# Rescheduling the bitonic edge sort so that one half runs ahead of the other, with looser in-row waits and one pooling semaphore folded into another

A Trainium2 kernel in raw Bass, reviewed for correctness before it was run.

## The reference

~~~python
import numpy as np
import jax
import jax.numpy as jnp
def _softmax(x, axis=-1):
    return jax.nn.softmax(x, axis=axis)
def _gelu(x):
    return jax.nn.gelu(x, approximate=True)
def _silu(x):
    return jax.nn.silu(x)
def _sigmoid(x):
    return jax.nn.sigmoid(x)
def _layernorm(x, axis=-1, eps=1e-05):
    m = jnp.mean(x, axis=axis, keepdims=True)
    v = jnp.var(x, axis=axis, keepdims=True)
    return (x - m) / jnp.sqrt(v + eps)
def _scatter_add(tgt, idx, src, axis=0):
    return tgt.at[idx].add(src)
def _segment_sum(src, seg, n):
    return jax.ops.segment_sum(src, seg, n)
kernel_name = 'mk_audio_tower_d1_tok_audfeat256_r4_2c658f'
def setup_inputs(seed: int=0):
    np.random.seed(seed)
    _w = jnp.asarray
    def _rec_inputs():
        import jax
        import jax.numpy as jnp
        _rk = jax.random.key(seed)
        x = -0.000154596 + 0.999967 * jax.random.normal(jax.random.fold_in(_rk, 1), (128, 256, 64), jnp.float32)
        return x
    x = _rec_inputs()
    def _L0_tok_setup():
        import jax, jax.numpy as jnp
        import numpy as np
        N, L, F = (32, 4096, 64)
        POOL = 4
        key = jax.random.key(seed)
        k1, k2 = jax.random.split(key)
        x = jax.random.normal(k1, (N, L, F), dtype=jnp.float32)
        W = jax.random.normal(k2, (F, F), dtype=jnp.float32) * (1.0 / np.sqrt(F))
        return {'x': x, 'W': W, 'pool_size': POOL}
    _L0_tok_all = _L0_tok_setup()
    _L0_tok_in = {k: v for k, v in _L0_tok_all.items() if k in ('W',)}
    del _L0_tok_all
    def _L0_attn_setup():
        import jax, jax.numpy as jnp
        import numpy as np
        F = 64
        key = jax.random.key(seed)
        ks = jax.random.split(key, 6)
        s = 1.0 / np.sqrt(F)
        x = jax.random.normal(ks[0], (16, 256, F), dtype=jnp.float32)
        W_alpha = jax.random.uniform(ks[1], (F, F), minval=-s, maxval=s, dtype=jnp.float32)
        W_beta = jax.random.uniform(ks[2], (F, F), minval=-s, maxval=s, dtype=jnp.float32)
        W_unary = jax.random.uniform(ks[3], (F, F), minval=-s, maxval=s, dtype=jnp.float32)
        b_unary = jax.random.uniform(ks[4], (F,), minval=-s, maxval=s, dtype=jnp.float32)
        W_r = jax.random.uniform(ks[5], (F, F), minval=-s, maxval=s, dtype=jnp.float32)
        return {'x': x, 'W_alpha': W_alpha, 'W_beta': W_beta, 'W_unary': W_unary, 'b_unary': b_unary, 'W_r': W_r}
    _L0_attn_all = _L0_attn_setup()
    _L0_attn_in = {k: v for k, v in _L0_attn_all.items() if k in ('W_alpha', 'W_beta', 'W_unary', 'b_unary', 'W_r')}
    del _L0_attn_all
    def _L0_ffn_setup():
        import jax, jax.numpy as jnp
        import numpy as np
        B, N, D = (16, 1024, 64)
        NUM_EXPERTS, TOP_K, HEADS = (4, 2, 4)
        N_EDGES = 262144
        LN_EPS = 1e-05
        def _layernorm(x, g, b):
            mu = x.mean(-1, keepdims=True)
            var = ((x - mu) ** 2).mean(-1, keepdims=True)
            return (x - mu) * jax.lax.rsqrt(var + LN_EPS) * g + b
        def _forward(x, edge_index, W_gat, att_src, att_dst, b_gat, ln_gamma, ln_beta, W1, b1, W2, b2):
            Bc, Nc, Dc = x.shape
            M = Bc * Nc
            x_flat = x.reshape(M, Dc)
            h = (x_flat @ W_gat).reshape(M, HEADS, NUM_EXPERTS)
            loops = jnp.arange(M, dtype=edge_index.dtype)
            src = jnp.concatenate([edge_index[0], loops])
            dst = jnp.concatenate([edge_index[1], loops])
            a_src = (h * att_src).sum(-1)
            a_dst = (h * att_dst).sum(-1)
            e = jax.nn.leaky_relu(a_src[src] + a_dst[dst], negative_slope=0.2)
            e_max = jax.ops.segment_max(e, dst, num_segments=M)
            ee = jnp.exp(e - e_max[dst])
            denom = jax.ops.segment_sum(ee, dst, num_segments=M)
            alpha = ee / (denom[dst] + 1e-16)
            msg = h[src] * alpha[:, :, None]
            agg = jax.ops.segment_sum(msg, dst, num_segments=M).reshape(M, HEADS * NUM_EXPERTS) + b_gat
            scores = _layernorm(agg, ln_gamma, ln_beta).reshape(M, HEADS, NUM_EXPERTS).mean(1)
            scores = scores.reshape(Bc, Nc, NUM_EXPERTS)
            topk_s, topk_i = jax.lax.top_k(scores, TOP_K)
            w = jax.nn.softmax(topk_s, axis=-1)
            out = jnp.zeros_like(x)
            for ei in range(NUM_EXPERTS):
                g = jnp.where(topk_i == ei, w, 0.0).sum(-1)
                hh = jax.nn.gelu(x @ W1[ei] + b1[ei], approximate=False)
                out = out + g[..., None] * (hh @ W2[ei] + b2[ei])
            return out
        key = jax.random.key(seed)
        ks = jax.random.split(key, 8)
        s = 0.05
        return {'x': jax.random.normal(ks[0], (B, N, D), jnp.float32), 'W_gat': jax.random.normal(ks[1], (D, HEADS * NUM_EXPERTS), jnp.float32) * s, 'att_src': jax.random.normal(ks[2], (HEADS, NUM_EXPERTS), jnp.float32) * s, 'att_dst': jax.random.normal(ks[3], (HEADS, NUM_EXPERTS), jnp.float32) * s, 'b_gat': jnp.zeros((HEADS * NUM_EXPERTS,), jnp.float32), 'ln_gamma': jnp.ones((HEADS * NUM_EXPERTS,), jnp.float32), 'ln_beta': jnp.zeros((HEADS * NUM_EXPERTS,), jnp.float32), 'W1': jax.random.normal(ks[4], (NUM_EXPERTS, D, 2 * D), jnp.float32) * s, 'b1': jnp.zeros((NUM_EXPERTS, 2 * D), jnp.float32), 'W2': jax.random.normal(ks[5], (NUM_EXPERTS, 2 * D, D), jnp.float32) * s, 'b2': jnp.zeros((NUM_EXPERTS, D), jnp.float32), 'edge_index': jax.random.randint(ks[6], (2, N_EDGES), 0, B * N, jnp.int32)}
    _L0_ffn_all = _L0_ffn_setup()
    _L0_ffn_in = {k: v for k, v in _L0_ffn_all.items() if k in ('W_gat', 'att_src', 'att_dst', 'b_gat', 'ln_gamma', 'ln_beta', 'W1', 'b1', 'W2', 'b2', 'edge_index')}
    del _L0_ffn_all
    return {'x': x, 'L0_tok_W': _L0_tok_in['W'], 'L0_attn_W_alpha': _L0_attn_in['W_alpha'], 'L0_attn_W_beta': _L0_attn_in['W_beta'], 'L0_attn_W_unary': _L0_attn_in['W_unary'], 'L0_attn_b_unary': _L0_attn_in['b_unary'], 'L0_attn_W_r': _L0_attn_in['W_r'], 'L0_ffn_W_gat': _L0_ffn_in['W_gat'], 'L0_ffn_att_src': _L0_ffn_in['att_src'], 'L0_ffn_att_dst': _L0_ffn_in['att_dst'], 'L0_ffn_b_gat': _L0_ffn_in['b_gat'], 'L0_ffn_ln_gamma': _L0_ffn_in['ln_gamma'], 'L0_ffn_ln_beta': _L0_ffn_in['ln_beta'], 'L0_ffn_W1': _L0_ffn_in['W1'], 'L0_ffn_b1': _L0_ffn_in['b1'], 'L0_ffn_W2': _L0_ffn_in['W2'], 'L0_ffn_b2': _L0_ffn_in['b2'], 'L0_ffn_edge_index': _L0_ffn_in['edge_index']}
def reference(x, L0_tok_W, L0_attn_W_alpha, L0_attn_W_beta, L0_attn_W_unary, L0_attn_b_unary, L0_attn_W_r, L0_ffn_W_gat, L0_ffn_att_src, L0_ffn_att_dst, L0_ffn_b_gat, L0_ffn_ln_gamma, L0_ffn_ln_beta, L0_ffn_W1, L0_ffn_b1, L0_ffn_W2, L0_ffn_b2, L0_ffn_edge_index):
    import jax
    import jax.numpy as jnp
    def _L0_tok_ref(x, W, pool_size):
        import jax, jax.numpy as jnp
        import numpy as np
        N, L, F = (32, 4096, 64)
        POOL = 4
        n, l, f = x.shape
        lc = l - l % pool_size
        xw = x[:, :lc, :].reshape(n, lc // pool_size, pool_size, f)
        raw = jnp.einsum('nlpf,fg->nlpg', xw, W)
        att = jax.nn.softmax(raw, axis=-2)
        return jnp.sum(xw * att, axis=-2)
    def _L0_attn_ref(x, W_alpha, W_beta, W_unary, b_unary, W_r):
        import jax, jax.numpy as jnp
        import numpy as np
        F = 64
        B, N, _ = x.shape
        alpha = jnp.einsum('bnf,gf->bng', x, W_alpha)
        beta = jnp.einsum('bnf,gf->bng', x, W_beta)
        unary = jnp.einsum('bnf,gf->bng', x, W_unary) + b_unary
        scores = jnp.einsum('bif,bjf->bij', alpha, beta)
        scores = scores * (1.0 - jnp.eye(N, dtype=x.dtype))
        att = jnp.einsum('bij,bjf->bif', scores, unary) / N
        out = jnp.einsum('bif,gf->big', att, W_r) + x
        return out
    def _L0_ffn_ref(x, W_gat, att_src, att_dst, b_gat, ln_gamma, ln_beta, W1, b1, W2, b2, edge_index):
        import jax, jax.numpy as jnp
        import numpy as np
        B, N, D = (16, 1024, 64)
        NUM_EXPERTS, TOP_K, HEADS = (4, 2, 4)
        N_EDGES = 262144
        LN_EPS = 1e-05
        def _layernorm(x, g, b):
            mu = x.mean(-1, keepdims=True)
            var = ((x - mu) ** 2).mean(-1, keepdims=True)
            return (x - mu) * jax.lax.rsqrt(var + LN_EPS) * g + b
        def _forward(x, edge_index, W_gat, att_src, att_dst, b_gat, ln_gamma, ln_beta, W1, b1, W2, b2):
            Bc, Nc, Dc = x.shape
            M = Bc * Nc
            x_flat = x.reshape(M, Dc)
            h = (x_flat @ W_gat).reshape(M, HEADS, NUM_EXPERTS)
            loops = jnp.arange(M, dtype=edge_index.dtype)
            src = jnp.concatenate([edge_index[0], loops])
            dst = jnp.concatenate([edge_index[1], loops])
            a_src = (h * att_src).sum(-1)
            a_dst = (h * att_dst).sum(-1)
            e = jax.nn.leaky_relu(a_src[src] + a_dst[dst], negative_slope=0.2)
            e_max = jax.ops.segment_max(e, dst, num_segments=M)
            ee = jnp.exp(e - e_max[dst])
            denom = jax.ops.segment_sum(ee, dst, num_segments=M)
            alpha = ee / (denom[dst] + 1e-16)
            msg = h[src] * alpha[:, :, None]
            agg = jax.ops.segment_sum(msg, dst, num_segments=M).reshape(M, HEADS * NUM_EXPERTS) + b_gat
            scores = _layernorm(agg, ln_gamma, ln_beta).reshape(M, HEADS, NUM_EXPERTS).mean(1)
            scores = scores.reshape(Bc, Nc, NUM_EXPERTS)
            topk_s, topk_i = jax.lax.top_k(scores, TOP_K)
            w = jax.nn.softmax(topk_s, axis=-1)
            out = jnp.zeros_like(x)
            for ei in range(NUM_EXPERTS):
                g = jnp.where(topk_i == ei, w, 0.0).sum(-1)
                hh = jax.nn.gelu(x @ W1[ei] + b1[ei], approximate=False)
                out = out + g[..., None] * (hh @ W2[ei] + b2[ei])
            return out
        return _forward(x, edge_index, W_gat, att_src, att_dst, b_gat, ln_gamma, ln_beta, W1, b1, W2, b2)
    h = _L0_tok_ref(x, L0_tok_W, 4)
    h = h + _L0_attn_ref(_layernorm(h, axis=-1), L0_attn_W_alpha, L0_attn_W_beta, L0_attn_W_unary, L0_attn_b_unary, L0_attn_W_r)
    h = h + _L0_ffn_ref(_layernorm(h, axis=-1), L0_ffn_W_gat, L0_ffn_att_src, L0_ffn_att_dst, L0_ffn_b_gat, L0_ffn_ln_gamma, L0_ffn_ln_beta, L0_ffn_W1, L0_ffn_b1, L0_ffn_W2, L0_ffn_b2, L0_ffn_edge_index)
    return h
_drawn_inputs = setup_inputs
def setup_inputs(seed=0):
    import zlib
    import numpy as np
    out = dict(_drawn_inputs(seed))
    spreads = {'L0_ffn_b_gat': (0.0, 2.0),
     'L0_ffn_ln_gamma': (1.0, 0.6),
     'L0_ffn_ln_beta': (0.0, 0.8),
     'L0_ffn_b1': (0.0, 0.649),
     'L0_ffn_b2': (0.0, 0.1)}
    factors = {'L0_attn_b_unary': 4.192,
     'L0_ffn_att_src': 64.0,
     'L0_ffn_att_dst': 183.183,
     'L0_ffn_W_gat': 4.577}
    for name, (base, spread) in spreads.items():
        noise = np.random.default_rng([zlib.crc32(name.encode()), seed]).standard_normal(out[name].shape)
        drawn = base * np.exp(spread * noise) if base else spread * noise
        out[name] = jnp.asarray(drawn.astype(out[name].dtype))
    for name, factor in factors.items():
        out[name] = (out[name] * factor).astype(out[name].dtype)
    return out
~~~

## The kernel before

This version passed the check below.

Parts that the change does not touch are left out, as marked.

~~~python
import numpy as np
from contextlib import ExitStack
import concourse.bass as bass
from concourse import mybir
F32 = mybir.dt.float32
I32 = mybir.dt.int32
BF16 = mybir.dt.bfloat16
ALU = mybir.AluOpType
ACT = mybir.ActivationFunctionType
AX = mybir.AxisListType
def audio_tower(nc, x, tok_w, w_alpha, w_beta, w_unary, b_unary, w_r, w_gat, att_src, att_dst,
                b_gat, ln_gamma, ln_beta, w1, b1, w2, b2, edges, out):
    P = 128
    B, L, F = x.shape
    POOL = 4
    SEQ = L // POOL
    M = B * SEQ
    TILES = M // P
    E = edges.shape[1]
    W = E // P
    HALF = W // 2
    NE, _, HID = w1.shape
    HEADS = att_src.shape[0]
    HC = HEADS * NE
    ROW = HC + HEADS
    EXT = HC + 2 * HEADS
    EPS = 1e-5
    BIG = 1e30
    SRC_BITS = M.bit_length() - 1
    NODE = 1 << (2 * SRC_BITS + 2)
    FAR = 1 << (2 * SRC_BITS + 1)
    LOG_W, LOG_E = W.bit_length() - 1, E.bit_length() - 1
    STEP = 128
    HEADS_N = E // STEP
    RANGE = M // P
    NS = RANGE + 1
    BLOCK_BIT = SRC_BITS + RANGE.bit_length() - 1
    WINDOW = 6
    C = 40
    HC2 = C // 2
    CHUNK = P * C
    MAX_CHUNKS = -(-E // CHUNK)
    ROOM = MAX_CHUNKS * CHUNK
    MAX_PASSES = -(-HEADS_N // WINDOW)
    PAD = 64
    OUTC = HEADS + HEADS + HC
    SUMS = HEADS + HC
    GA = 4
    FRAMES = 4
    GB = 4
    NB = TILES // GB
    GE = 8
    NG = TILES // GE
    sorted_rows = nc.dram_tensor("sorted_rows", (HEADS_N + 1, STEP), F32).ap()
    sorted_padded = nc.dram_tensor("sorted_padded", (PAD + ROOM + 2 * CHUNK,), F32).ap()
    table = nc.dram_tensor("table", (M, ROW), F32).ap()
    inject = nc.dram_tensor("inject", (E + M, HEADS), F32).ap()
    results = nc.dram_tensor("results", (ROOM, OUTC), F32).ap()
    with ExitStack() as ctx:
        def sb(name, shape, dt=F32):
            return ctx.enter_context(nc.sbuf_tensor(name, shape, dt))
        def sem(name):
            return ctx.enter_context(nc.semaphore(name))
        ident = sb("ident", [P, P])
        lane = sb("lane", [P, 1], I32)
        lane_bit = sb("lane_bit", [P, LOG_E - LOG_W + 1], I32)
        sign = sb("sign", [P, LOG_E - LOG_W + 1])
        turn = sb("turn", [P, LOG_E - LOG_W + 1])
        pair_mask = sb("pair_mask", [P, P])
        zeros = sb("zeros", [P, 528])
# ... lines 71 to 125 left out
        def carve(base, at, *shape, partitions=P):
# ... lines 127 to 129 left out
            if len(shape) > 1:
                ap = ap.rearrange(f"p ({' '.join(names)}) -> p {' '.join(names)}",
                                  **{n: s for n, s in zip(names[1:], shape[1:])})
            return ap, at + size
        def several(n, at, *shape, **kw):
            made = []
            for _ in range(n):
                a, at = carve(arena, at, *shape, **kw)
                made.append(a)
            return made, at
        x_t, after = several(3, 0, GB * P, partitions=F + 1)
        frames, at = several(FRAMES, after, GA, POOL * F)
# ... lines 142 to 194 left out
        HPP = HEADS_N // P
        head_i = sb("head_i", [P, HPP], I32)
        head_block = sb("head_block", [P, HPP])
        heads_under = [sb(f"heads_under{i}", [P, 2, 2, P + 1], BF16) for i in range(2)]
        SUMMED = HPP // 2 % 2
        ones_col = sb("ones_col", [P, 1], BF16)
        windows = [sort[0][:, i * WINDOW * STEP:(i + 1) * WINDOW * STEP] for i in range(2)]
        win_key = sort[1][:, 0:WINDOW * STEP].bitcast(I32)
        win_diff = sort[1][:, WINDOW * STEP:2 * WINDOW * STEP]
        win_node = sb("win_node", [P, WINDOW * STEP], BF16)
        less = [sort[i][:, 2 * WINDOW * STEP:5 * WINDOW * STEP // 2].bitcast(BF16) for i in range(2)]
        pt = [ctx.enter_context(nc.psum_tensor(f"pt{i}", [P, 1024], F32)) for i in range(4)]
        names = """weights_in edges_in frames_in0 frames_in1 frames_in2 frames_in3 lane_ready ident_ready mask_ready
            node_ready zeros_ready prep_pe prep_act prep_dve v_chain sorted_ops turned up_done down_done
            hi_ready frames_free frames_t_done frames_t_ready logits_done logits_free shifted pool_exp
            pool_steps pool_max pooled p_chain inverse norm_mean norm_centred norm_squared norm_var norm_sd norm_scale norm_done x_t_done x_t_ready t_done t_ready
            score_done score_ready score_masked att_done att_ready attn_added ext_x_done
            ext_x_ready ext_done ext_ready hidden_done hidden_ready expert_done expert_ready
            b2_in b2_split srt_out heads_split heads_counted sizes_ready win_idx0 win_idx1 win_in0 win_in1 w_chain0 w_chain1 sides_ready sides_turned far_row_ready table_out zero_out scatter_ready scattered
            keys_in keys_free inj_in inj_free idx_a idx_b rows_a_in rows_b_in rows_a_free rows_b_free
            e_chain h_copied tail_ready tail_t state_ready carry_t exp_go exp_done res_ready res_out
            ends_in0 ends_in1 ends_in2 clamped_in mg_go mg_exp f_chain var_go sd_ready gate_go gate_exp own_go own_exp gated last_gated
            y_done out_done pad_out results_zero held_pe held_pool""".split()
        S = {n: sem(n) for n in names}
        def hold(eng, name, value):
            eng.wait_ge(S[name], value)
            eng.sem_inc(S["held_" + ("pe" if eng is nc.tensor else "pool")], 1)
        class Counted:
            def __init__(self, eng, s, first=0):
# ... lines 224 to 232 left out
        IN_ROW = LOG_W - 1
        IN_ROW_OPS = 4 * IN_ROW * (IN_ROW + 1) // 2
        def level_start(k):
            ops, cur = IN_ROW_OPS, (IN_ROW * (IN_ROW + 1) // 2) % 2
            for j in range(LOG_W, k):
                if j == LOG_W:
                    ops += 2 + 4 * (LOG_W - 1)
                    cur = (cur + 1 + LOG_W) % 2
                else:
                    ops += 4 * (j - LOG_W) + 2 + 12 + 28
                    cur = (cur + j - LOG_W - 1 + 4 + 7) % 2
            return ops, cur
        def level_down(k):
            ops, cur = level_start(k)
            return ops + 4 * (k - LOG_W) + 2 + 12, (cur + k - LOG_W - 1 + 4) % 2
        SORT_OPS, SORT_END = level_start(LOG_E + 1)
        def half(buf, i):
            return sort[buf][:, i * HALF:(i + 1) * HALF]
        def pairs(ap, s):
            return ap.rearrange("p (a t s) -> p a t s", t=2, s=s)
        MEAN_STAGE, VAR_STAGE = 42, 49
        TURN_SLOT = 1
        none = range(0)
        FIRST_SLOTS = range(0, 5)
        ATTENTION = {12: (range(5, 7), range(7, 10)), 13: (range(10, 13), range(13, 16)), 14: (range(16, 19), none)}
        NORM_LEVEL = LOG_W + 3
        NODES = {15: (none, range(0, 4)), 16: (range(4, 9), none)}
        EXPERT = {16: (none, range(0, 2)), 17: (range(2, 5), range(5, 8)), 18: (range(8, 11), range(11, 14))}
        LAST_SLOTS = range(14, NE * NG + 1)
        N_WEIGHTS = 19 + 3 * NE
        PARTS = ((0, 12), (12, 24), (36, 28))
        GATHERS = HC2 * 16
        FIND_SLOT, COUNT_SLOT, ROWS_SLOT = LAST_SLOTS[8], LAST_SLOTS[15], LAST_SLOTS[9]
        @block.sync
        def _(sp):
# ... lines 268 to 270 left out
            n_w = 0
            for dst, src in (
                (tok_w2[0:F, 0:F], tok_w), (tok_w2[F:P, F:P], tok_w), (wa[:], w_alpha), (wb[:], w_beta),
                (wu[:, 0:F], w_unary), (wu[:, F:F + 1], b_unary.rearrange("(f a) -> f a", a=1)),
# ... lines 275 to 277 left out
            ):
                if n_w == 0:
                    sp.wait_ge(S["zeros_ready"], 2)
                sp.dma_start(dst, src).then_inc(S["weights_in"], 16)
                n_w += 1
            assert n_w == 10
            sp.dma_start(b2_row[:, 0, :], b2.rearrange("(a e) f -> a (e f)", a=1)).then_inc(S["b2_in"], 16)
            fr = x.rearrange("b (s w) f -> (b s) (w f)", w=POOL).rearrange("(t p) c -> p t c", p=P)
            with sp.Fori(0, TILES // GA // FRAMES) as k:
                for s in range(FRAMES):
                    i = FRAMES * k + s
                    sp.wait_ge(S["frames_free"], i + 1)
                    sp.dma_start(frames[s], fr[:, bass.ds(i * GA, GA), :])\
                      .then_inc(S[f"frames_in{s}"], 16)
            for dst, src in (
                (w1_s[:], w1.rearrange("e d f -> d e f")), (w2_s[:], w2.rearrange("e f d -> f e d")),
                *[(b1_s[:, e:e + 1], b1[e, :].rearrange("(f a) -> f a", a=1)) for e in range(NE)],
                (bg[:], b_gat.partition_broadcast(P)), (gamma[:], ln_gamma.partition_broadcast(P)),
                (beta[:], ln_beta.partition_broadcast(P)),
            ):
                sp.dma_start(dst, src).then_inc(S["weights_in"], 16)
            sp.wait_ge(S["b2_split"], 1)
            for i in range(3):
# ... lines 301 to 320 left out
            sp.dma_start(sorted_rows[HEADS_N:HEADS_N + 1, :], far_row[:]).then_inc(S["pad_out"], 16)
            sp.wait_ge(S["sorted_ops"], SORT_OPS)
            done = sort[SORT_END]
            sp.dma_start(sorted_rows[0:HEADS_N, :].rearrange("(p c) s -> p (c s)", p=P), done[:]).then_inc(S["srt_out"], 16)
# ... lines 325 to 364 left out
        def _(pool):
# ... lines 366 to 384 left out
            CHAIN = ch.n + 3
# ... lines 386 to 396 left out
            A_OPS = 3
            with pool.Fori(0, TILES // GA // FRAMES) as k:
                for s in range(FRAMES):
# ... lines 400 to 403 left out
                    mine = bass.ds(i * GA, GA)
                    pool.wait_ge(S["pool_exp"], i + 1)
                    ch.mark(g.tensor_tensor(tr[:, :, 0:2], lg[:, :, 0:2], lg[:, :, 2:4], ALU.add))
                    ch.link(g.tensor_tensor(fr, fr, lg, ALU.mult))
# ... lines 408 to 411 left out
                    pool.wait_ge(S["pooled"], 2 * i + 2)
                    pool.sem_inc(S["frames_free"], 1)
            def over(ap):
                return ap.unsqueeze(2).broadcast_to([P, TILES, F])
            def centre(n):
                pool.wait_ge(S["norm_mean"], n)
# ... lines 418 to 426 left out
            with pool.Fori(0, NB // 2) as k:
                for r in range(2):
                    n = 2 * k + r
                    hold(pool, "score_ready", n + 1)
                    g.tensor_tensor(score[r], score[r], pair_mask[:].unsqueeze(1).broadcast_to([P, GB, P]),
                                    ALU.mult).then_inc(S["score_masked"], 1)
# ... lines 433 to 435 left out
                    pool.wait_ge(S["p_chain"], CHAIN + 1 + n)
                    hold(pool, "att_ready", n + 1)
                    g.tensor_tensor(h[:, mine, :], h[:, mine, :], attended[r], ALU.add)\
                     .then_inc(S["attn_added"], 1)
# ... lines 440 to 445 left out
            for cls in range(2):
                passes = pool.value_load(sizes_i[0:1, cls:cls + 1], min_val=1, max_val=MAX_PASSES)
                with pool.Fori(0, passes) as r:
                    hold(pool, f"win_idx{cls}", r + 1)
                    for j in range(WINDOW):
                        g.indirect_dma_start(windows[cls][:, j * STEP:(j + 1) * STEP], None, sorted_rows,
                                             bass.IndirectOffsetOnAxis(ap=win_i[:, cls, j:j + 1], axis=0))\
                         .then_inc(S[f"win_in{cls}"], 16)
            def gather(k):
# ... lines 455 to 457 left out
                ):
                    hold(pool, ready, k + 1)
                    hold(pool, free, 2 * k + 2)
                    for c in range(HC2):
                        g.indirect_dma_start(rows[:, c, :], None, table,
# ... lines 463 to 473 left out
            with pool.Fori(1, chunks) as k:
                gather(k)
            hold(pool, "res_out", 16 * chunks + 16)
            for i, (first, n) in enumerate(PARTS):
                for t in range(first, first + n):
# ... lines 479 to 482 left out
        def _(act):
            a = nc.scalar
            def copy(dst, src, **kw):
                return a.activation(dst, src, ACT.Copy, **kw)
            act.wait_ge(S["prep_pe"], 1)
            copy(w_score[:], pt[0][0:F, 0:F]).then_inc(S["prep_act"], 1)
            copy(wr_t[:], pt[0][0:F, 128:128 + F]).then_inc(S["prep_act"], 1)
            copy(wg_t[:], pt[0][0:HC, 256:256 + F]).then_inc(S["prep_act"], 1)
            act.wait_ge(S["prep_pe"], 2)
            copy(w_value[:], pt[1][0:F + 1, 0:F], scale=1.0 / SEQ).then_inc(S["prep_act"], 1)
            copy(w_ext[:, HC:EXT], pt[1][0:F, 128:128 + 2 * HEADS]).then_inc(S["prep_act"], 1)
            with act.Fori(0, TILES // GA // 2) as k:
                for s in range(2):
                    i = 2 * k + s
                    act.wait_ge(S["frames_t_done"], i + 1)
                    copy(frames_t[s].rearrange("p a b -> p (a b)"), pt[2 * s][:]).then_inc(S["frames_t_ready"], 1)
                    lg = logits[s].rearrange("p a b c -> p (a b c)")
                    act.wait_ge(S["shifted"], i + 1)
                    a.activation(lg, lg, ACT.Exp).then_inc(S["pool_exp"], 1)
            act.wait_ge(S["pooled"], 2 * (TILES // GA))
            a.activation(square, xn[:], ACT.Ln).then_inc(S["inverse"], 1)
            act.wait_ge(S["inverse"], 1)
            a.activation(square, square, ACT.Exp, scale=-1.0).then_inc(S["inverse"], 1)
            def squares(n):
                act.wait_ge(S["norm_centred"], n)
                a.activation(square, xn[:], ACT.Square).then_inc(S["norm_squared"], 1)
            def root(n):
                act.wait_ge(S["norm_var"], n)
                a.activation(stat[:, 1], stat[:, 1], ACT.Sqrt).then_inc(S["norm_sd"], 1)
            squares(1)
            root(1)
            def turned(k):
                ops, cur = level_start(k)
                for i in range(2):
                    act.wait_ge(S["sorted_ops"], ops - 2 * (1 - i))
                    copy(half(1 - cur, i), half(cur, i), scale=turn[:, k - LOG_W:k - LOG_W + 1])\
                        .then_inc(S["turned"], 1)
            def attention_slot(j):
                if j < NB:
                    act.wait_ge(S["x_t_done"], j + 1)
                    copy(x_t[j % 3][0:F, :], pt[2][0:F, 0:GB * P]).then_inc(S["x_t_ready"], 1)
                if 0 <= j - 1 < NB:
                    n = j - 1
                    act.wait_ge(S["t_done"], n + 1)
                    copy(t_t[n % 2], pt[2][0:F, 512:512 + GB * P]).then_inc(S["t_ready"], 1)
                    copy(value[n % 3].rearrange("p a b -> p (a b)"), pt[3][:, 512:512 + GB * F])\
                        .then_inc(S["t_ready"], 1)
# ... lines 530 to 572 left out
            for j in FIRST_SLOTS:
                if j == TURN_SLOT:
                    turned(LOG_W)
                attention_slot(j)
            for k in range(LOG_W + 1, LOG_E + 1):
                turned(k)
                cur = level_start(k)[1]
                d = 2 ** (k - LOG_W - 1)
                n = k - LOG_W - 1
                for i in range(2):
                    act.wait_ge(S["up_done"], 2 * n + i + 1)
                    copy(pairs(half(1 - cur, i), d)[:, :, 1], pairs(pt[i][:], d)[:, :, 1])\
                        .then_inc(S["hi_ready"], 1)
                if k == NORM_LEVEL + 1:
                    root(2)
                beside(k, 0)
                cur = level_down(k)[1]
                for i in range(2):
                    act.wait_ge(S["down_done"], 2 * n + i + 1)
                    copy(pairs(half(cur, i), P // 2)[:, :, 1], pairs(pt[i][:], P // 2)[:, :, 1])\
                        .then_inc(S["hi_ready"], 1)
                if k == NORM_LEVEL:
                    squares(2)
                beside(k, 1)
            def copy_rows(k):
                for i, (rows, landed, free) in enumerate(((rows_a, "rows_a_in", "rows_a_free"),
# ... lines 599 to 602 left out
                    act.wait_ge(S["h_copied"], 2 * k + i + 1)
                    act.sem_inc(S[free], 1)
            for j in LAST_SLOTS:
                if j == ROWS_SLOT:
# ... lines 607 to 637 left out
        def _(pe):
# ... lines 639 to 643 left out
            t.transpose(pt[0][0:HC, 256:256 + F], w_ext[:, 0:HC], ident[0:F, 0:F]).then_inc(S["prep_pe"], 1)
            pe.wait_ge(S["prep_act"], 3)
            pe.wait_ge(S["prep_dve"], 1)
            t.matmul(pt[1][0:F + 1, 0:F], wu[:], wr_t[:], start=True, stop=True)
            t.matmul(pt[1][0:F, 128:128 + 2 * HEADS], wg_t[:], att_sel[:].rearrange("p a b -> p (a b)"),
                     start=True, stop=True).then_inc(S["prep_pe"], 1)
            pe.wait_ge(S["prep_act"], 5)
            with pe.Fori(0, TILES // GA // FRAMES) as k:
                for f in range(FRAMES):
                    i = FRAMES * k + f
                    s = f % 2
                    hold(pe, f"frames_in{f}", 16 * (k + 1))
                    hold(pe, "logits_free", i + 1)
                    for j in range(GA * POOL // 2):
                        ins = t.transpose(pt[2 * s][:, j * P:(j + 1) * P],
                                          frames[f][:, j // 2, (j % 2) * P:(j % 2 + 1) * P], ident[:])
                    ins.then_inc(S["frames_t_done"], 1)
                    hold(pe, "frames_t_ready", i + 1)
                    for j in range(GA * POOL // 2):
                        ins = t.matmul(pt[2 * s + 1][:, j * P:(j + 1) * P], frames_t[s][:, j, :], tok_w2[:],
                                       start=True, stop=True)
                    ins.then_inc(S["logits_done"], 1)
            def attention_slot(j):
                if j < NB:
                    if j >= 1:
# ... lines 669 to 695 left out
                if 0 <= j - 3 < NB:
                    n = j - 3
                    pe.wait_ge(S["score_masked"], n + 1)
                    pe.wait_ge(S["t_ready"], 2 * min(j, NB))
                    for i in range(GB):
                        ins = t.matmul(pt[3][:, 768 + i * F:768 + (i + 1) * F], score[n % 2][:, i, :],
# ... lines 702 to 722 left out
            def expert_slot(j):
                if j == 0:
                    pe.wait_ge(S["ext_x_ready"], NG)
                else:
                    pe.wait_ge(S["hidden_ready"], j)
                if j < NE * NG:
# ... lines 729 to 753 left out
                attention_slot(j)
            for k in range(LOG_W + 1, LOG_E + 1):
                cur = level_start(k)[1]
                for i in range(2):
                    pe.wait_ge(S["turned"], 2 * (k - LOG_W) + i + 1)
                    for b in range(HALF // P):
                        ins = t.transpose(pt[i][:, b * P:(b + 1) * P], half(1 - cur, i)[:, b * P:(b + 1) * P],
                                          ident[:])
                    ins.then_inc(S["up_done"], 1)
                beside(k, 0)
                ops, cur = level_down(k)
                for i in range(2):
                    pe.wait_ge(S["sorted_ops"], ops - 2 * (1 - i))
                    for b in range(HALF // P):
                        ins = t.transpose(pt[i][:, b * P:(b + 1) * P], half(cur, i)[:, b * P:(b + 1) * P],
                                          ident[:])
                    ins.then_inc(S["down_done"], 1)
                beside(k, 1)
            pe.wait_ge(S["heads_split"], 1)
            for cls in range(2):
                for i in range(2):
                    t.matmul(pt[0][:, cls:cls + 1], heads_under[i][:, SUMMED, cls, 0:P], ones_col[:],
                             start=(i == 0), stop=(i == 1))
            for i in range(2):
                ins = t.matmul(pt[0][0:1, 512:512 + 2 * (P + 1)], ones_col[:],
# ... lines 779 to 794 left out
            with pe.Fori(0, chunks) as k:
                for r, (n, state) in enumerate(((HEADS, state_d), (HEADS, state_m), (SUMS, state_s))):
                    hold(pe, "tail_ready", 3 * k + r + 1)
                    for j in range(2):
                        ins = t.transpose(pt[3][0:n, j * P:(j + 1) * P], tails[:, j, 0:n], ident[:])
                    ins.then_inc(S["tail_t"], 1)
                    hold(pe, "state_ready", 3 * k + r + 1)
                    t.transpose(pt[3][:, 512:512 + n], state[:, 0:P], ident[0:n, 0:n]).then_inc(S["carry_t"], 1)
        @block.vector
        def _(dve):
# ... lines 805 to 807 left out
            dve.wait_ge(S["lane_ready"], 1)
            for m in range(LOG_E - LOG_W + 1):
                last = v.tensor_scalar(lane_bit[:, m:m + 1], lane[:], m, 1, ALU.logical_shift_right,
                                       ALU.bitwise_and)
# ... lines 812 to 822 left out
            mark(v.tensor_scalar(dst_w, dst_w, SRC_BITS, NODE, ALU.logical_shift_left, ALU.bitwise_or))
            link(v.tensor_scalar(src_w, src_w, float(M - 1), 0.0, ALU.min, ALU.max))
            link(v.tensor_tensor(dst_w, dst_w, far_w, ALU.bitwise_or))
            link(v.tensor_tensor(dst_w, dst_w, src_w, ALU.bitwise_or))
# ... lines 827 to 843 left out
            ended = [0, 0]
            ops = 0
            def compare(halves, lo, hi, lesser, greater):
                nonlocal ops
                v.tensor_tensor(lesser, lo, hi, ALU.min).then_inc(S["sorted_ops"], 1)
                v.tensor_tensor(greater, lo, hi, ALU.max).then_inc(S["sorted_ops"], 1)
                ops += 2
                for i in halves:
                    ended[i] = ops
            def one_half(i, src, dst, d, hi=None):
                if ended[i]:
                    dve.wait_ge(S["sorted_ops"], ended[i])
                a, b = pairs(src, d), pairs(dst, d)
                compare((i,), a[:, :, 0], a[:, :, 1] if hi is None else pairs(hi, d)[:, :, 1],
                        b[:, :, 0], b[:, :, 1])
            def both_halves(cur, d):
                for i in range(2):
                    one_half(i, half(cur, i), half(1 - cur, i), d)
                return 1 - cur
            def across_halves(cur):
                dve.wait_ge(S["sorted_ops"], max(ended))
                compare((0, 1), half(cur, 0), half(cur, 1), half(1 - cur, 0), half(1 - cur, 1))
                return 1 - cur
            def shift_logits(i):
                s = i % 2
                lg = pt[2 * s + 1][:].rearrange("p (t w f) -> p t w f", w=POOL, f=F)
                most = tree[s][:, :, 2]
                dve.wait_ge(S["logits_done"], i + 1)
                if i >= 2:
                    dve.wait_ge(S["pooled"], 2 * (i - 1))
                v.tensor_reduce(most, lg.rearrange("p t w f -> p t f w"), AX.X, ALU.max).then_inc(S["pool_max"], 1)
                dve.wait_ge(S["pool_max"], i + 1)
                v.tensor_tensor(logits[s], lg, most.unsqueeze(2).broadcast_to([P, GA, POOL, F]), ALU.subtract)\
                 .then_inc(S["shifted"], 1)
                dve.wait_ge(S["shifted"], i + 1)
                dve.sem_inc(S["logits_free"], 1)
            def means(n):
                link(v.tensor_reduce(stat[:, 0], h[:], AX.X, ALU.add))
                v.tensor_scalar(stat[:, 0], stat[:, 0], 1.0 / F, None, ALU.mult).then_inc(S["norm_mean"], 1)
            def variances(n):
                dve.wait_ge(S["norm_squared"], n)
                link(v.tensor_reduce(stat[:, 1], square, AX.X, ALU.add))
                v.tensor_scalar(stat[:, 1], stat[:, 1], 1.0 / F, EPS, ALU.mult, ALU.add).then_inc(S["norm_var"], 1)
            def factors(n):
                dve.wait_ge(S["norm_sd"], n)
                v.reciprocal(stat[:, 1], stat[:, 1]).then_inc(S["norm_scale"], 1)
            dve.sem_inc(S["frames_free"], FRAMES)
            dve.sem_inc(S["logits_free"], 2)
            cur, stages = 0, 0
            for k in range(1, LOG_W):
                for j in range(k - 1, -1, -1):
                    if ops:
                        dve.wait_ge(S["sorted_ops"], ops)
                    a, b = (sort[s][:].rearrange("p (u r a t s) -> p u r a t s", r=2, a=2 ** (k - j - 1), t=2,
                                                 s=2 ** j) for s in (cur, 1 - cur))
                    for r in range(2):
                        compare((0, 1), a[:, :, r, :, 0], a[:, :, r, :, 1], b[:, :, r, :, r], b[:, :, r, :, 1 - r])
                    cur = 1 - cur
                    stages += 1
                    if stages % 2 == 0 and stages // 2 <= TILES // GA:
                        shift_logits(stages // 2 - 1)
                    if stages == MEAN_STAGE:
                        dve.wait_ge(S["inverse"], 3)
                        link(v.scalar_tensor_tensor(xn[:], xn[:], 2.0, square, ALU.subtract, ALU.mult))
                        link(v.scalar_tensor_tensor(h[:], h[:], -1.0, xn[:], ALU.mult, ALU.mult))
                        means(1)
                    if stages == VAR_STAGE:
                        variances(1)
                    if stages == VAR_STAGE + 1:
                        factors(1)
            cur = 1 - cur
            dve.wait_ge(S["turned"], 2)
            cur = across_halves(cur)
            for j in range(LOG_W - 2, -1, -1):
                cur = both_halves(cur, 2 ** j)
            assert (ops, cur) == level_start(LOG_W + 1)
            for k in range(LOG_W + 1, LOG_E + 1):
                n = k - LOG_W - 1
                for i in range(2):
                    dve.wait_ge(S["hi_ready"], 4 * n + i + 1)
                    one_half(i, pt[i][:], half(cur, i), 2 ** n, hi=half(1 - cur, i))
                if k == NORM_LEVEL + 1:
                    variances(2)
                for m in range(n - 1, -1, -1):
                    cur = both_halves(cur, 2 ** m)
                cur = across_halves(cur)
                if k == NORM_LEVEL + 1:
                    factors(2)
                for d in (4 * P, 2 * P, P):
                    cur = both_halves(cur, d)
                assert (ops, cur) == level_down(k)
                if k == NORM_LEVEL:
                    dve.wait_ge(S["attn_added"], NB)
                    means(2)
                for i in range(2):
                    dve.wait_ge(S["hi_ready"], 4 * n + i + 3)
                    one_half(i, pt[i][:], half(1 - cur, i), P // 2, hi=half(cur, i))
                cur = 1 - cur
                for m in range(5, -1, -1):
                    cur = both_halves(cur, 2 ** m)
            assert (ops, cur) == (SORT_OPS, SORT_END)
            heads = sort[SORT_END][:].rearrange("p (c s) -> p c s", s=STEP)[:, :, 0].bitcast(I32)
            dve.wait_ge(S["sorted_ops"], SORT_OPS)
            link(v.tensor_scalar(head_i[:], heads, BLOCK_BIT, None, ALU.logical_shift_right))
            link(v.tensor_copy(head_block[:], head_i[:]))
            flat_row = block_row[:].rearrange("p a b -> p (a b)")
            for c in range(HPP // 2):
                for i in range(2):
                    acc = heads_under[i][:].rearrange("p n a b -> p n (a b)")
                    if c >= 1:
                        dve.wait_ge(S["v_chain"], c1.n - 1)
                    mark(v.scalar_tensor_tensor(acc[:, (c + 1) % 2], flat_row, head_block[:, 2 * c + i:2 * c + i + 1],
                                                acc[:, c % 2], ALU.is_gt, ALU.add))
            dve.wait_ge(S["v_chain"], c1.n)
            dve.sem_inc(S["heads_split"], 1)
            dve.wait_ge(S["heads_counted"], 1)
            link(v.tensor_copy(under_row[:], pt[0][0:1, 512:512 + 2 * (P + 1)].rearrange("p (a b) -> p a b", a=2)))
# ... lines 961 to 979 left out
            def window_rows(ch, cls):
                ch.link(v.tensor_scalar(under[:, 0:WINDOW], win_row[:, cls], float(HEADS_N), None, ALU.min))
                ch.link(v.tensor_copy(win_i[:, cls], under[:, 0:WINDOW]))
                dve.sem_inc(S[f"win_idx{cls}"], 1)
                ch.link(v.tensor_scalar(win_row[:, cls], win_row[:, cls], float(WINDOW), None, ALU.add))
            window_rows(c1, 0)
            window_rows(c1, 1)
            def words_under(cls):
                passes = dve.value_load(sizes_i[0:1, cls:cls + 1], min_val=1, max_val=MAX_PASSES)
                OPS = NS + 7
                with dve.Fori(0, passes) as r:
# ... lines 991 to 994 left out
                    cw.link(v.tensor_scalar(win_diff, win_key, first_key[:, cls:cls + 1], -1.0, ALU.subtract, ALU.max))
                    cw.link(v.tensor_scalar(win_node[:], win_diff, float(RANGE + 1), None, ALU.min))
                    for t in range(NS):
                        if t >= 2:
# ... lines 999 to 1009 left out
            def sources(ch, idx, first, ready):
                ch.mark(v.tensor_scalar(idx[:], keys[:, 1 + first:1 + first + HC2], M - 1, None, ALU.bitwise_and))
                dve.wait_ge(ch.s, ch.first + ch.n)
                dve.sem_inc(S[ready], 1)
            segments(c1)
            sources(c1, src_a, 0, "idx_a")
            sources(c1, src_b, HC2, "idx_b")
            dve.sem_inc(S["keys_free"], 1)
            dve.sem_inc(S["rows_a_free"], 2)
            dve.sem_inc(S["rows_b_free"], 2)
            words_under(0)
            start, end, some, far = (sides[:, i, 0] for i in range(4))
# ... lines 1022 to 1043 left out
            link(v.tensor_scalar(has[:, 1], count[:, 1], 0.0, None, ALU.is_gt))
            dve.sem_inc(S["inj_free"], 1)
            dve.sem_inc(S["exp_go"], 3)
            dve.sem_inc(S["res_out"], 16)
            chunks = dve.value_load(sizes_i[0:1, 2:3], min_val=2, max_val=MAX_CHUNKS)
            EDGE_OPS = 89
            with dve.Fori(0, chunks) as k:
# ... lines 1051 to 1059 left out
                SUM, TOP = (ALU.mult, ALU.add), (ALU.add, ALU.max)
                ch.link(v.tensor_copy(same[:], same_next[:]))
                ch.mark(v.tensor_scalar(fence[:], same[:], 1.0, BIG, ALU.subtract, ALU.mult))
                ch.mark(v.tensor_reduce(lasts[:], same[:], AX.X, ALU.min))
                dve.wait_ge(S["keys_in"], 16 * (k + 2))
                segments(ch)
                def arrived(i, rows, landed, free, idx, ready):
                    dve.wait_ge(S[landed], GATHERS * (k + 1))
                    sources(ch, idx, i * HC2, ready)
                    ch.link(v.tensor_copy(a_s[:, :, i * HC2:(i + 1) * HC2],
                                          rows[:, :, HC:ROW].rearrange("p c o -> p o c")))
                    dve.sem_inc(S[free], 1)
                arrived(0, rows_a, "rows_a_in", "rows_a_free", src_a, "idx_a")
                dve.wait_ge(S["inj_in"], 16 * (k + 1))
# ... lines 1074 to 1081 left out
                dve.wait_ge(ch.s, ch.first + ch.n)
                dve.sem_inc(S["inj_free"], 1)
                arrived(1, rows_b, "rows_b_in", "rows_b_free", src_b, "idx_b")
                dve.sem_inc(S["keys_free"], 1)
                ch.link(v.tensor_tensor(logit, a_s[:], a_d[:], ALU.add))
                ch.link(v.scalar_tensor_tensor(logit, logit, 0.2, logit, ALU.mult, ALU.max))
# ... lines 1088 to 1098 left out
                ch.link(v.tensor_tensor(keep, top[:, :, 0:C], top[:, :, 1:], ALU.subtract))
                v.tensor_scalar(keep, keep, 0.0, None, ALU.min).then_inc(S["exp_go"], 1)
                v.tensor_tensor(wgt[:, 0:HEADS], logit, top[:, :, 1:], ALU.subtract).then_inc(S["exp_go"], 1)
                ch.link(v.tensor_tensor(passing[:], carry_m[:], top[:, :, C], ALU.subtract))
                v.scalar_tensor_tensor(passing[:], passing[:], 0.0, lasts[:].broadcast_to([P, HEADS]), ALU.min,
                                       ALU.add).then_inc(S["exp_go"], 1)
                dve.wait_ge(S["exp_done"], 3 * k + 1)
# ... lines 1106 to 1112 left out
                def head(c):
                    return c if c < HEADS else (c - HEADS) // NE
                for c in range(SUMS):
                    ch.mark(v.tensor_tensor_scan(part[:, c], keep[:, head(c)], wgt[:, c], 0.0, *SUM))
# ... lines 1117 to 1133 left out
            def by_head(ap, n=TILES):
                return ap.unsqueeze(2).broadcast_to([P, n, HEADS])
            a_dst = ext[:, :, ROW:EXT]
            last_row = clamped[:].unsqueeze(1).broadcast_to([P, TILES, ROW])
# ... lines 1138 to 1234 left out
_INS = ["x", "L0_tok_W", "L0_attn_W_alpha", "L0_attn_W_beta", "L0_attn_W_unary", "L0_attn_b_unary",
# ... lines 1236 to 1238 left out
def kernel(**inputs):
# ... lines 1240 to 1243 left out
    for name in _INS:
        a = np.ascontiguousarray(inputs[name])
        arrays[f"in_{name}"] = a
        args.append(nc.dram_tensor(f"in_{name}", a.shape, mybir.dt.from_np(a.dtype), kind="ExternalInput").ap())
    b, l, f = inputs["x"].shape
    args.append(nc.dram_tensor("out_0", (b, l // 4, f), F32, kind="ExternalOutput").ap())
# ... lines 1250 to 1253 left out
~~~

## The change

The Vector engine stalls in the sort because each compare stage waits for the stage just issued. The change splits dependent work more finely. In-row stages wait per direction block `r`, and in later phases half 0 runs two or three steps ahead of half 1 through `ahead`, so that ScalarE and TensorE can start on half 0 sooner. It also drops `logits_free` and one Vector wait per pooling step by letting `shifted` start at 2 and serve both the exp and the PSUM release.

~~~diff
--- before.py
+++ after.py
@@ -205,9 +205,9 @@
         less = [sort[i][:, 2 * WINDOW * STEP:5 * WINDOW * STEP // 2].bitcast(BF16) for i in range(2)]
         pt = [ctx.enter_context(nc.psum_tensor(f"pt{i}", [P, 1024], F32)) for i in range(4)]
         names = """weights_in edges_in frames_in0 frames_in1 frames_in2 frames_in3 lane_ready ident_ready mask_ready
             node_ready zeros_ready prep_pe prep_act prep_dve v_chain sorted_ops turned up_done down_done
-            hi_ready frames_free frames_t_done frames_t_ready logits_done logits_free shifted pool_exp
+            hi_ready frames_free frames_t_done frames_t_ready logits_done  shifted pool_exp
             pool_steps pool_max pooled p_chain inverse norm_mean norm_centred norm_squared norm_var norm_sd norm_scale norm_done x_t_done x_t_ready t_done t_ready
             score_done score_ready score_masked att_done att_ready attn_added ext_x_done
             ext_x_ready ext_done ext_ready hidden_done hidden_ready expert_done expert_ready
             b2_in b2_split srt_out heads_split heads_counted sizes_ready win_idx0 win_idx1 win_in0 win_in1 w_chain0 w_chain1 sides_ready sides_turned far_row_ready table_out zero_out scatter_ready scattered
@@ -245,8 +245,11 @@
         def level_down(k):
             ops, cur = level_start(k)
             return ops + 4 * (k - LOG_W) + 2 + 12, (cur + k - LOG_W - 1 + 4) % 2
         SORT_OPS, SORT_END = level_start(LOG_E + 1)
+        AHEAD_ROWS, AHEAD_UP, AHEAD_DOWN = 3, 2, 2
+        def ended_rows(k, i):
+            return level_start(k)[0] - 2 * (1 - i) * (AHEAD_ROWS if k > LOG_W else 1)
         def half(buf, i):
             return sort[buf][:, i * HALF:(i + 1) * HALF]
         def pairs(ap, s):
             return ap.rearrange("p (a t s) -> p a t s", t=2, s=s)
@@ -496,9 +499,9 @@
                     i = 2 * k + s
                     act.wait_ge(S["frames_t_done"], i + 1)
                     copy(frames_t[s].rearrange("p a b -> p (a b)"), pt[2 * s][:]).then_inc(S["frames_t_ready"], 1)
                     lg = logits[s].rearrange("p a b c -> p (a b c)")
-                    act.wait_ge(S["shifted"], i + 1)
+                    act.wait_ge(S["shifted"], i + 3)
                     a.activation(lg, lg, ACT.Exp).then_inc(S["pool_exp"], 1)
             act.wait_ge(S["pooled"], 2 * (TILES // GA))
             a.activation(square, xn[:], ACT.Ln).then_inc(S["inverse"], 1)
             act.wait_ge(S["inverse"], 1)
@@ -511,11 +514,11 @@
                 a.activation(stat[:, 1], stat[:, 1], ACT.Sqrt).then_inc(S["norm_sd"], 1)
             squares(1)
             root(1)
             def turned(k):
-                ops, cur = level_start(k)
+                cur = level_start(k)[1]
                 for i in range(2):
-                    act.wait_ge(S["sorted_ops"], ops - 2 * (1 - i))
+                    act.wait_ge(S["sorted_ops"], ended_rows(k, i))
                     copy(half(1 - cur, i), half(cur, i), scale=turn[:, k - LOG_W:k - LOG_W + 1])\
                         .then_inc(S["turned"], 1)
             def attention_slot(j):
                 if j < NB:
@@ -652,9 +655,9 @@
                 for f in range(FRAMES):
                     i = FRAMES * k + f
                     s = f % 2
                     hold(pe, f"frames_in{f}", 16 * (k + 1))
-                    hold(pe, "logits_free", i + 1)
+                    hold(pe, "shifted", i + 1)
                     for j in range(GA * POOL // 2):
                         ins = t.transpose(pt[2 * s][:, j * P:(j + 1) * P],
                                           frames[f][:, j // 2, (j % 2) * P:(j % 2 + 1) * P], ident[:])
                     ins.then_inc(S["frames_t_done"], 1)
@@ -762,9 +765,9 @@
                     ins.then_inc(S["up_done"], 1)
                 beside(k, 0)
                 ops, cur = level_down(k)
                 for i in range(2):
-                    pe.wait_ge(S["sorted_ops"], ops - 2 * (1 - i))
+                    pe.wait_ge(S["sorted_ops"], ops - 2 * (1 - i) * AHEAD_DOWN)
                     for b in range(HALF // P):
                         ins = t.transpose(pt[i][:, b * P:(b + 1) * P], half(cur, i)[:, b * P:(b + 1) * P],
                                           ident[:])
                     ins.then_inc(S["down_done"], 1)
@@ -855,12 +858,14 @@
                     dve.wait_ge(S["sorted_ops"], ended[i])
                 a, b = pairs(src, d), pairs(dst, d)
                 compare((i,), a[:, :, 0], a[:, :, 1] if hi is None else pairs(hi, d)[:, :, 1],
                         b[:, :, 0], b[:, :, 1])
-            def both_halves(cur, d):
-                for i in range(2):
-                    one_half(i, half(cur, i), half(1 - cur, i), d)
-                return 1 - cur
+            def ahead(n, lead, step):
+                for m in range(n + lead):
+                    if m < n:
+                        step(0, m)
+                    if m >= lead:
+                        step(1, m - lead)
             def across_halves(cur):
                 dve.wait_ge(S["sorted_ops"], max(ended))
                 compare((0, 1), half(cur, 0), half(cur, 1), half(1 - cur, 0), half(1 - cur, 1))
                 return 1 - cur
@@ -874,10 +879,8 @@
                 v.tensor_reduce(most, lg.rearrange("p t w f -> p t f w"), AX.X, ALU.max).then_inc(S["pool_max"], 1)
                 dve.wait_ge(S["pool_max"], i + 1)
                 v.tensor_tensor(logits[s], lg, most.unsqueeze(2).broadcast_to([P, GA, POOL, F]), ALU.subtract)\
                  .then_inc(S["shifted"], 1)
-                dve.wait_ge(S["shifted"], i + 1)
-                dve.sem_inc(S["logits_free"], 1)
             def means(n):
                 link(v.tensor_reduce(stat[:, 0], h[:], AX.X, ALU.add))
                 v.tensor_scalar(stat[:, 0], stat[:, 0], 1.0 / F, None, ALU.mult).then_inc(S["norm_mean"], 1)
             def variances(n):
@@ -887,17 +890,17 @@
             def factors(n):
                 dve.wait_ge(S["norm_sd"], n)
                 v.reciprocal(stat[:, 1], stat[:, 1]).then_inc(S["norm_scale"], 1)
             dve.sem_inc(S["frames_free"], FRAMES)
-            dve.sem_inc(S["logits_free"], 2)
+            dve.sem_inc(S["shifted"], 2)
             cur, stages = 0, 0
             for k in range(1, LOG_W):
                 for j in range(k - 1, -1, -1):
-                    if ops:
-                        dve.wait_ge(S["sorted_ops"], ops)
                     a, b = (sort[s][:].rearrange("p (u r a t s) -> p u r a t s", r=2, a=2 ** (k - j - 1), t=2,
                                                  s=2 ** j) for s in (cur, 1 - cur))
                     for r in range(2):
+                        if ops:
+                            dve.wait_ge(S["sorted_ops"], ops - 2 if j < k - 1 or r == 1 else ops)
                         compare((0, 1), a[:, :, r, :, 0], a[:, :, r, :, 1], b[:, :, r, :, r], b[:, :, r, :, 1 - r])
                     cur = 1 - cur
                     stages += 1
                     if stages % 2 == 0 and stages // 2 <= TILES // GA:
@@ -913,35 +916,48 @@
                         factors(1)
             cur = 1 - cur
             dve.wait_ge(S["turned"], 2)
             cur = across_halves(cur)
-            for j in range(LOG_W - 2, -1, -1):
-                cur = both_halves(cur, 2 ** j)
+            def rows_step(i, m):
+                src = (cur + m) % 2
+                one_half(i, half(src, i), half(1 - src, i), 2 ** (LOG_W - 2 - m))
+            ahead(LOG_W - 1, AHEAD_ROWS, rows_step)
+            cur = (cur + LOG_W - 1) % 2
             assert (ops, cur) == level_start(LOG_W + 1)
             for k in range(LOG_W + 1, LOG_E + 1):
                 n = k - LOG_W - 1
-                for i in range(2):
-                    dve.wait_ge(S["hi_ready"], 4 * n + i + 1)
-                    one_half(i, pt[i][:], half(cur, i), 2 ** n, hi=half(1 - cur, i))
+                def up_step(i, m):
+                    if m == 0:
+                        dve.wait_ge(S["hi_ready"], 4 * n + i + 1)
+                        one_half(i, pt[i][:], half(cur, i), 2 ** n, hi=half(1 - cur, i))
+                    else:
+                        src = (cur + m - 1) % 2
+                        one_half(i, half(src, i), half(1 - src, i), 2 ** (n - m))
+                ahead(n + 1, min(AHEAD_UP, n + 1), up_step)
+                cur = (cur + n) % 2
                 if k == NORM_LEVEL + 1:
                     variances(2)
-                for m in range(n - 1, -1, -1):
-                    cur = both_halves(cur, 2 ** m)
                 cur = across_halves(cur)
                 if k == NORM_LEVEL + 1:
                     factors(2)
-                for d in (4 * P, 2 * P, P):
-                    cur = both_halves(cur, d)
+                def columns_step(i, m):
+                    src = (cur + m) % 2
+                    one_half(i, half(src, i), half(1 - src, i), 4 * P >> m)
+                ahead(3, AHEAD_DOWN, columns_step)
+                cur = (cur + 3) % 2
                 assert (ops, cur) == level_down(k)
                 if k == NORM_LEVEL:
                     dve.wait_ge(S["attn_added"], NB)
                     means(2)
-                for i in range(2):
-                    dve.wait_ge(S["hi_ready"], 4 * n + i + 3)
-                    one_half(i, pt[i][:], half(1 - cur, i), P // 2, hi=half(cur, i))
-                cur = 1 - cur
-                for m in range(5, -1, -1):
-                    cur = both_halves(cur, 2 ** m)
+                def down_step(i, m):
+                    if m == 0:
+                        dve.wait_ge(S["hi_ready"], 4 * n + i + 3)
+                        one_half(i, pt[i][:], half(1 - cur, i), P // 2, hi=half(cur, i))
+                    else:
+                        src = (cur + m) % 2
+                        one_half(i, half(src, i), half(1 - src, i), P // 2 >> m)
+                ahead(7, AHEAD_ROWS, down_step)
+                cur = (cur + 7) % 2
             assert (ops, cur) == (SORT_OPS, SORT_END)
             heads = sort[SORT_END][:].rearrange("p (c s) -> p c s", s=STEP)[:, :, 0].bitcast(I32)
             dve.wait_ge(S["sorted_ops"], SORT_OPS)
             link(v.tensor_scalar(head_i[:], heads, BLOCK_BIT, None, ALU.logical_shift_right))
~~~

## The check

The check is the build for the chip, then a run in the instruction-level simulator with its race detector on. The run must end, and the outputs must be finite and agree with the reference within bounds. The ways it can end:

A. it passes
B. a data race: two accesses to the same memory (SBUF, PSUM or DRAM) that nothing orders, a PSUM bank conflict among them
C. a semaphore race: a wait that different increments can meet, or an increment or clear that is not ordered with a wait and can change what the wait sees
D. deadlock or hang: instructions wait on each other for ever, whether the build finds the cycle, the simulator stops, or the run times out
E. NaN or inf turns up in an output or on the way
F. wrong values: finite, but they differ from the reference by more than the check allows
G. a read of memory that was never written or still holds another tile's data, or an access out of bounds
H. the build refuses the kernel: no space, an operand or instruction that the hardware rules do not allow, or a check of the builder such as low-precision accumulation
I. the chip stops the program with an error

## The review, before the run

Sizes: W=2048, HALF=1024, LOG_W=11, LOG_E=18, 16 pooling groups, `IN_ROW_OPS`=220.

**In-row stages (least trusted).** The Trainium skill's VectorE page says the drain does not make a same-engine read-after-write safe, so each wait must cover its producers.
- For `j < k-1`, block `r` is the same 2^k-column set as in the stage before. `r=0` waits `ops-2`, which covers the previous `r=0` pair. `r=1` also waits `ops-2`, but `ops` has grown by 2, so that covers the whole previous stage.
- For `j == k-1` the blocks merge. `r=0` waits `ops`, and `r=1` waits `ops-2`, again the whole previous stage.
- Writes go to `sort[1-cur]`, block `r`, whose readers in the previous stage are the same operations waited for.
- The previous stage's `r=1` may still be in flight beside the new `r=0`. Their columns interleave but are disjoint. Only a detector that compares bounding ranges would object. The old code already had interleaved writes in flight (`lesser` and `greater`).
- At `k=1, r=1` the wait is for 0, which is trivially met. The two blocks of that first stage are independent.

**Row phase after `turned(LOG_W)`.** `ended_rows(11, 0)` is 218. The last in-row stage's `r=0` is exactly columns 0..1023, so half 0 is finished. `ahead(10, 3, rows_step)` emits 20 steps, 40 operations, giving 222+40=262 and `cur`=1, as `level_start(12)` says. `one_half` still waits `ended[i]`, and each half touches only its own columns of both buffers.

**Early starts.** With lead 3, half 0's last step is followed by four half-1 steps, so it ends at `ops-8`. ScalarE waits for `ops-6`, which is conservative. In the column phase the order is (0,0) (0,1) (0,2) (1,0) (1,1) (1,2). Half 0 ends at `ops-6` and TensorE waits for `ops-4`. Half 1 still waits for the full count in both cases.

**Up and down steps.** `up_step` writes `half(cur, i)` first, then alternates with distances 2^(n-1)..1. `min(AHEAD_UP, n+1)` makes n=0 emit (0,0), (1,0). `P // 2 >> m` gives 64, 32..1 and `4 * P >> m` gives 512, 256, 128. Parity advances by n, 1, 3 and 7, and counts of 4(n+1)+2+12+28 agree with `level_start` and `level_down`. `hi_ready` is waited at 4n+1, 4n+2, 4n+3, 4n+4, in ScalarE's order. The closures read `cur` and `n` before either changes.

**Buffers in flight.** While half 0 runs ahead, TensorE and ScalarE may still handle half 1, but only `half(*, 1)` and `pt[1]`. Each `pt[i]` is 4 KiB, two whole banks, so work on `pt[0]` and `pt[1]` cannot meet in a bank. `pt[0]` is rewritten only after `turned` or the `sorted_ops` count, both past its last Vector read.

**`shifted`.** It starts at 2 and gains one per `shift_logits`. ScalarE waits `i + 3`, so exactly shift i has finished. TensorE waits `i + 1`, so shift i-2, the previous user of `pt[2*s + 1]`, has finished; groups 0 and 1 use the initial 2. All increments come from the Vector engine in order, and `exp_go` already mixes `sem_inc` with `then_inc` this way. The removed self-wait is covered: reuse of `tree[s]` and `logits[s]` waits `pooled` at 2(i-1), which follows exp and so shift i-2. The last groups are covered through `inverse`.

**Deadlock.** `variances(2)` moves after the up steps. Those need only `hi_ready`, which ScalarE issues before `root(2)`. `factors(2)` still follows `across_halves`. No cycle appears.

**Values.** The same comparisons run on the same data, so numerics, shapes and initialisation are unchanged.

Chances: A 0.88, B 0.05, C 0.02, D 0.015, E 0.003, F 0.012, G 0.005, H 0.01, I 0.005.

Forecast: A

## The result

The version passed the check.

## Why

The pass shows that no race, hang or wrong value appeared in one simulated run. No run with a part left out is shown, so the reasons below come from the code.

**In-row stages.** The view is `"p (u r a t s) -> p u r a t s"` with `a=2 ** (k - j - 1)`, so each `r` block is 2^k columns for every `j` of one `k`. The wait is `ops - 2 if j < k - 1 or r == 1 else ops`.
- Within one `k`, block 0 needs only the block-0 pair of the stage before, and that pair ends two operations before `ops`.
- For block 1, `ops` has grown by 2, so `ops - 2` is the whole previous stage.
- When `k` rises, the new block 0 holds both old blocks, and that case waits for the full `ops`.

Waiting for `ops - 2` in every case would let block 0 of a new `k` read columns that the previous block 1 is still writing. The Trainium skill's VectorE page says the drain does not order such a read.

**Half 0 released early.** With `AHEAD_ROWS` = 3, the last step of half 0 in `ahead(10, 3)` is followed by four steps of half 1, eight operations. In `level_start(12)` terms it ends at 262 - 8 = 254, and `ended_rows` waits for 256. In the column phase, `ahead(3, 2)` leaves three half-1 steps, so half 0 ends at `ops - 6`, while TensorE waits for `ops - 2 * (1 - i) * AHEAD_DOWN`, which is `ops - 4`.

The formula stays safe only while the lead does not exceed the number of steps. With `AHEAD_DOWN` = 4, half 0 would still end at `ops - 6` while TensorE waited for `ops - 8`, and it could transpose half-finished data (not run).

**Steps inside a half.** `one_half` waits for `ended[i]`, whose count covers the previous step of that half. Apart from step 0 of the up and down phases, whose input comes from TensorE and ScalarE behind `hi_ready`, that step is both the producer of the new input and the last reader of the new output. `across_halves` waits for `max(ended)`, which joins the halves again. The asserts against `level_start` and `level_down` fix the counts and parity that the other engines use.

**PSUM.** Each `pt[i]` is 1024 fp32 columns, 4 KiB, two whole banks. `pt[0]` can therefore be rewritten while half 1 uses `pt[1]`. In the sort code shown, Vector reads `pt[0]` in step 0 of an up or down phase, before the count that TensorE or ScalarE waits for.

**`shifted` in two roles.** It starts at 2 through `dve.sem_inc(S["shifted"], 2)`.
- ScalarE's `i + 3` means that shift i is finished.
- TensorE's `i + 1` means that shift i-2 is finished. That shift is the previous reader of the same `pt[2 * s + 1]`.

Leaving ScalarE at `i + 1` would let the first two exps run with no shift done. The removed Vector self-wait is not missed: the increment now used sits on the subtract itself, and reuse of `logits[s]` waits for `pooled` at `2 * (i - 1)`, which lies behind the exp. After the last groups, ScalarE waits for `pooled` at 32 before it can reach `turned`.

The evidence does not settle whether the schedule is faster. It also does not show how much slack the left-out `beside` work leaves.

## On a chip

The pass leaves open the time saved and the overlap of engines on silicon, neither of which was run on a chip. The Trainium skill's PSUM page says that two engines on one bank and quadrant at the same time raise an error on silicon, but the sort code shown keeps the halves in separate banks and orders the users of `pt[0]` and `pt[1]` by semaphores. Nothing shown measures two Vector operations in flight on interleaved columns, which the in-row stages now use more freely.

## The review in hindsight

The forecast of A was right. The step that decided it was the case split on the in-row wait: it used the 2^k block size to show that `ops - 2` covers the producers within one `k`, and that at the change of `k` block 0 keeps the full `ops`. Working out where half 0 ends (`ops-8` and `ops-6`) against the counts waited for (`ops-6` and `ops-4`) closed the other main risk with numbers.

Two points could be tighter. The review calls ScalarE's early-start wait conservative but does not say that the formula is safe only while the lead is at most the step count. It also says that the last pooling groups are "covered through `inverse`", though one of the three increments of `inverse` stands in lines left out. The printed line `act.wait_ge(S["pooled"], 2 * (TILES // GA))` proves it more directly for ScalarE, and so for `turned`.

## What to carry to other kernels

When a schedule is reordered and a consumer waits for a count short of the total, write out the issue order and count the operations after the last one the consumer needs; check the formula again at the largest lead. When a wait is narrowed to part of a buffer, check the step where the partition itself changes, because there the old parts may merge. When one semaphore takes over a second role, recompute every waiter's threshold with the initial value included, and keep the increment on the producing instruction.
